# A change to a kernel

A Trainium2 kernel in raw Bass. Each change is traced through the code before it is run; then its result is given, and at the end why.

## The inputs

From the reference program:

~~~python
kernel_name = 'mk_perceiver_d2_seqx_r8_117eb7'
~~~

The reference program's inputs, by name, type and shape:

~~~text
x: float32 [2, 128, 128]
ctx_1024: float32 [2, 2048, 128]
mask_BxS2_ik0: int32 [2, 2048]
L0_xattn_Wq: float32 [128, 128]
L0_xattn_bq: float32 [128]
L0_xattn_Wk: float32 [128, 128]
L0_xattn_bk: float32 [128]
L0_xattn_Wv: float32 [128, 128]
L0_xattn_bv: float32 [128]
L0_xattn_Wo: float32 [128, 128]
L0_xattn_bo: float32 [128]
L0_attn_Wq: float32 [128, 128]
L0_attn_Wk: float32 [128, 128]
L0_attn_Wv: float32 [128, 128]
L0_attn_Wo: float32 [128, 128]
L0_ffn_Wr: float32 [128, 8]
L0_ffn_br: float32 [8]
L0_ffn_W1: float32 [8, 128, 512]
L0_ffn_b1: float32 [8, 512]
L0_ffn_W2: float32 [8, 512, 128]
L0_ffn_b2: float32 [8, 128]
L1_xattn_Wq: float32 [128, 128]
L1_xattn_Wkv: float32 [128, 256]
L1_xattn_Wproj: float32 [128, 128]
L1_xattn_bproj: float32 [128]
L1_attn_W_in: float32 [128, 512]
L1_attn_b_in: float32 [512]
L1_attn_conv_w: float32 [256, 1, 4]
L1_attn_conv_b: float32 [256]
L1_attn_W_bc: float32 [256, 512]
L1_attn_b_bc: float32 [512]
L1_attn_log_decay: float32 [256]
L1_attn_W_out: float32 [256, 128]
L1_attn_b_out: float32 [128]
L1_ffn_w_gate: float32 [512, 128]
L1_ffn_w_up: float32 [512, 128]
L1_ffn_w_down: float32 [128, 512]
~~~

## The kernel

This version passes the check below. Parts that the changes do not touch are left out, as marked.

~~~python
import concourse.bass as bass
from concourse import mybir
from contextlib import ExitStack
import numpy as np
ALU = mybir.AluOpType
ACT = mybir.ActivationFunctionType
AX = mybir.AxisListType
F32 = mybir.dt.float32
BF16 = mybir.dt.bfloat16
I32 = mybir.dt.int32
U32 = mybir.dt.uint32
P = 128
B = 2
H, DH = 16, 8
G = 4
J = H // G
CTX = 2048
NT = CTX // P
NS = 2
E, SLOTS, CAP = 8, 32, 20
HC = 4
EPS = 1e-5
SCALE = DH ** -0.5
NEG = -1e30
WARM = dict(A_greatest=5, A_second=2, C_route=8, start=17, A_q=4, A_norm=4, B_norm=4, C_norm=9, D_norm=8, E_conv=4, E_gate=2, E_norm=12)
ZEROED = 11
MAGIC = 1.5 * 2 ** 23
VG = H // G * 32 + DH
LAST = (1, 2, 3, 0)
def columns(**widths):
    at, out = 0, {}
    for name, w in widths.items():
        out[name] = (at, at + w)
        at += w
    return out, at
FIRST, FIRST_W = columns(wq=P, wk=P, wv=P, bq=1, bk=1, ctx=B * P)
CONST, CONST_W = columns(ident=P, causal=P, causalT=P, before=P, cos=P, sin=P, scaled=J, row=J, row16=J * G, slot=SLOTS, tile=1,
                         batch=B, expert=E)
CONSTB, CONSTB_W = columns(ident=P, causal=P, causalT=P, before=P)
SELF, SELF_W = columns(wq=P, wqs=P, wk=P, wks=P, wv=P, wo=P)
ROWS, ROWS_W = columns(bv=P, bo=P, br=E, bproj=P, bout=P, cb=P)
MOE, MOE_W = columns(wr=E, b1=E * HC, b2=2 * P)
CROSS, CROSS_W = columns(wq=P, wk=P, wv=P, wo=P)
SCAN, SCAN_W = columns(win=4 * P, bin=4, cw=8, cb=2, bbc=4, ld=2, wout=2 * P, wbc=8 * P)
FFN, FFN_W = columns(gate=4 * P, up=4 * P, down=4 * P)
def program(nc, d):
    with ExitStack() as ctx:
        def sb(name, shape, dt=F32):
            return ctx.enter_context(nc.sbuf_tensor(name, shape, dt))
        def ps(name, shape, dt=F32):
            return ctx.enter_context(nc.psum_tensor(name, shape, dt))
        made = {}
        def sem(name):
            if name not in made:
                made[name] = ctx.enter_context(nc.semaphore(name))
            return made[name]
        EACH = dict(qd=(0, 2, 3), kt=(0, 1, 3), kb=(0, 0, 0), mj=(0, 0, 0), os=(0, 0, 0), z=(0, 0, 0), att=(0, 0, 0), attT=(0, 0, 0),
                    at=(0, 0, 0), mq=(0, 2, 4), qb=(0, 0, 0), qs=(0, 4, 8), ks=(0, 4, 8),
                    ex=(0, 4, 8))
        def upto(p, name, n, unit=0):
            return n if unit >= B else EACH.get(name, (0, 2, 4))["ABD".index(p[0])] + n
        X = sb("X", [P, B, P])
# ... lines 63 to 75 left out
        def part(t, table, name):
            a, b = table[name]
            return t[:, a:b]
        def tile(t, b):
            return t[:, b * P:(b + 1) * P]
        ident = part(const, CONST, "ident")
        identb = part(constb, CONSTB, "ident")
        headed = part(const, CONST, "scaled")
# ... lines 84 to 95 left out
        QT = sb("QT", [P, B, P])
        KT = sb("KT", [P, B * NS, P])
        QB = sb("QB", [P, B, J, P])
        KB = sb("KB", [P, B * NS, J, P])
        rope = sb("rope", [P, 2, 2, P])
        VA = sb("VA", [P, B, G * VG])
        VB = sb("VB", [P, B, G * VG])
        oneg = sb("oneg", [P, G * 40])
        VX = sb("VX", [P, B * NS, H, 32])
        MX = sb("MX", [P, B, NS, G, J])
        R = sb("R", [P, B, G, 32])
        EX = sb("EX", [P, B, J, P])
        PX = sb("PX", [P, B * NS, G, J * P])
        OS = sb("OS", [P, B, G * P])
        RSUM = sb("RSUM", [P, B, H])
        MQ = sb("MQ", [P, B, 32])
        RC = sb("RC", [P, B, P])
        att = sb("att", [P, B, H, DH])
        AT = sb("AT", [P, B, P])
        blocks = PX[:, :, :, :].rearrange("p u g n -> p (u g n)").rearrange("p (a j k) -> p a j k", j=NS * J, k=P)
        PR = blocks[:, 0:4]
        PT = blocks[:, 4:8]
# ... lines 118 to 204 left out
        sh = sb("sh", [P, B])
        banks = ps("banks", [P, 8, 512])
        S = banks[:, 0:4, :]
        T = banks[:, 4:6, :]
        O = banks[:, 6, :]
        D = banks[:, 7, :]
        def bank(half, g):
            return banks[:, 4 * half + g, :]
        def quarter(t, g):
            return t[32 * g:32 * g + 32]
# ... lines 215 to 255 left out
        def _(e):
# ... lines 257 to 266 left out
            def power_both(n):
                e.wait_ge(sem("veps"), B * (n + 1))
                e.tensor_tensor(rstd[:, :], veps[:, :], neghalf[:, :], ALU.pow).then_inc(sem("rstd"), B)
            def power(n):
                for b in range(B):
                    e.wait_ge(sem("veps"), B * n + b + 1)
                    e.tensor_tensor(rstd[:, b:b + 1], veps[:, b:b + 1], neghalf[:, 0:1], ALU.pow).then_inc(sem("rstd"), 1)
            e.wait_ge(sem("pool_const"), 4)
            e.wait_ge(sem("const_in"), 16)
            def spread_queries(p, batches):
                for b in batches:
                    e.wait_ge(sem("qt"), upto(p, "qt", b + 1))
                    e.tensor_tensor(QB[:, b, :, :], QT[:, b, :].unsqueeze(1).to_broadcast([P, J, P]),
                                    headed.unsqueeze(2).to_broadcast([P, J, P]), ALU.mult).then_inc(sem("qb"), 1)
# ... lines 281 to 292 left out
            for m in range(3):
# ... lines 294 to 297 left out
                e.wait_ge(sem("w_round"), 3 * m + 1)
                e.tensor_scalar(wtmp[:, :], wtmp[:, :], MAGIC, 1.0, ALU.subtract, ALU.min).then_inc(sem("w_round"), 1)
                e.wait_ge(sem("w_round"), 3 * m + 2)
                e.tensor_scalar(wq3[:, m, :], wtmp[:, :], -1.0, None, ALU.max).then_inc(sem("w_round"), 1)
# ... lines 302 to 310 left out
        def _(e):
            e.dma_start(const[:, :], d["const"]).then_inc(sem("const_in"), 16)
            e.wait_ge(sem("const_in"), 16)
            e.activation(constb[:, :], const[:, 0:CONSTB_W], ACT.Copy).then_inc(sem("constb"), 1)
            def exps(p, u, half, order, bias=0.0):
                for k, g in enumerate(order):
                    e.wait_ge(sem(f"ks{u}"), upto(p, "ks", k + 1, u))
                    e.activation(PX[:, u, g, :], bank(half, g), ACT.Exp, bias=bias).then_inc(sem(f"ex{u}"), 1)
            def heads_out(p, b, source):
                e.wait_ge(sem("pv"), upto(p, "pv", b + 1))
                e.activation(OS[:, b, :], source, ACT.Copy).then_inc(sem("os"), 1)
            def heads_turned(p, b, source):
                e.wait_ge(sem("attT"), upto(p, "attT", b + 1))
                e.activation(AT[:, b, :], source, ACT.Copy).then_inc(sem("at"), 1)
            def attention(p):
                for b in range(B):
                    exps(p, b, b, range(G))
            def values_out(v, b, source):
                out = v[:, b, :].rearrange("p (g x) -> p g x", g=G)[:, :, 0:32 * J].rearrange("p g (j x) -> p g j x", j=J)
                e.activation(out[:, :, :, 0:DH], source.rearrange("p (g j d) -> p g j d", g=G, j=J), ACT.Copy)\
                    .then_inc(sem("va"), 1)
            def xn_transposed(n, b):
                e.wait_ge(sem("xn_t"), B * n + b + 1)
                e.activation(tile(xnT, b), T[:, b, 0:P], ACT.Copy).then_inc(sem("xnT"), 1)
            e.wait_ge(sem("A_k"), 1)
            e.activation(KT[:, 0:B, :].rearrange("p b k -> p (b k)"), O[:, 0:B * P], ACT.Identity,
                         bias=part(first, FIRST, "bk")).then_inc(sem("kt"), 1)
            e.wait_ge(sem("pool_zero"), ZEROED)
            for b in range(B):
# ... lines 340 to 343 left out
            for b in range(B):
                e.wait_ge(sem("A_q"), b + 1)
                e.activation(QT[:, b, :], T[:, b, P:2 * P], ACT.Identity,
                             bias=part(first, FIRST, "bq")).then_inc(sem("qt"), 1)
            attention("A_")
            for b in range(B):
                xn_transposed(1, b)
                e.wait_ge(sem("B_v"), b + 1)
                values_out(VB, b, T[:, b, P:2 * P])
            for j in range(J):
                e.wait_ge(sem("qt"), upto("B_", "qt", 2))
                last = e.activation(QB[:, 1, j, :], QT[:, 1, :], ACT.Copy, scale=headed[:, j:j + 1])
            last.then_inc(sem("qa"), 1)
            attention("B_")
            e.wait_ge(sem("D_k"), 1)
            e.activation(KT[:, :, :].rearrange("p t k -> p (t k)"), S[:, 0, :], ACT.Copy).then_inc(sem("kt"), 1)
            xn_transposed(2, 0)
            e.wait_ge(sem("D_v"), 1)
            for s in range(B * NS):
                e.activation(VX[:, s, :, 0:DH], S[:, 1, s * P:(s + 1) * P].rearrange("p (h d) -> p h d", d=DH),
                             ACT.Copy).then_inc(sem("va"), 1)
            xn_transposed(2, 1)
            e.wait_ge(sem("C_lg"), 1)
# ... lines 367 to 369 left out
            for b in range(B):
                e.wait_ge(sem("C_buf"), b + 1)
                e.activation(buf[:, :, b, :], T[:, b, 0:E * SLOTS].rearrange("p (e s) -> p e s", e=E),
                             ACT.Copy).then_inc(sem("C_bufs"), 1)
            e.wait_ge(sem("C_ct"), 1)
            e.activation(combT[:, :, :, :].rearrange("p b h t -> p (b h t)"), D[:, :], ACT.Copy).then_inc(sem("C_cts"), 1)
            def weight_sums():
                e.wait_ge(sem("late_in"), 32)
                for m in range(3):
                    if m:
                        e.wait_ge(sem("wabs"), m)
                    e.activation(wjunk[:, :], ffn[:, m * HC * P:(m + 1) * HC * P], ACT.Abs,
                                 accum_out=wabs[:, m:m + 1]).then_inc(sem("wabs"), 1)
            weight_sums()
            for i in range(4):
                e.wait_ge(sem("C_hb"), i + 1)
                t = hid[:, 2 * i:2 * i + 2, :, :]
                e.activation(t, t, ACT.Relu).then_inc(sem("C_h"), 1)
            e.wait_ge(sem("D_masks"), 1)
            e.activation(biasR[:, :, :].rearrange("p t k -> p (t k)"), T[:, 0, :], ACT.Copy).then_inc(sem("D_bias"), 1)
            e.activation(biasK[:, :], T[:, 1, 0:12], ACT.Copy).then_inc(sem("D_bias"), 1)
            for b in range(B):
                xn_transposed(3, b)
            for b in range(B):
                e.wait_ge(sem("D_q"), b + 1)
                e.activation(QT[:, b, :], T[:, b, P:2 * P], ACT.Copy).then_inc(sem("qt"), 1)
            many = e.value_load(most[0:1, 0:1], min_val=0, max_val=NT)
            e.wait_ge(sem("D_bias"), 2)
            exps("D_", 0, 0, range(G), biasK[:, 0:1])
            exps("D_", 1, 0, range(G), biasK[:, 1:2])
            heads_out("D_", 0, bank(0, 0))
            exps("D_", 2, 1, range(G), biasK[:, 2:3])
            exps("D_", 3, 0, LAST, biasK[:, 3:4])
# ... lines 403 to 405 left out
            with e.If(many > NS):
                for b in range(B):
# ... lines 408 to 414 left out
                    e.wait_ge(sem(f"g_attT{b}"), 1)
                    e.activation(AT[:, b, :], T[:, 1, 0:P], ACT.Copy).then_inc(sem("g_at"), 1)
            for b in range(B):
                xn_transposed(4, b)
# ... lines 419 to 427 left out
            e.wait_ge(sem("E_convp"), 1)
            e.activation(th[:, 1, :], T[:, 0, 0:B * P], ACT.Tanh, scale=0.5).then_inc(sem("E_th"), 1)
            e.wait_ge(sem("E_conv"), 1)
            e.activation(th[:, 0, :], conv[:, :, :].rearrange("p b t -> p (b t)"), ACT.Tanh,
                         scale=0.5).then_inc(sem("E_th"), 1)
            for b in range(B):
                e.wait_ge(sem("F_gate"), 2 * b + 1)
                e.wait_ge(sem("F_ch"), 1)
                e.activation(thf[:, b, :], S[:, 2 * b, :], ACT.Tanh, scale=ch[:, b:b + 1]).then_inc(sem("F_th"), 1)
            e.wait_ge(sem("F_hqt"), 1)
            e.activation(hqT[:, 0, :, :].rearrange("p h t -> p (h t)"),
                         T[:, 0, :].bitcast(BF16)[:, 0:HC * P], ACT.Copy).then_inc(sem("F_hqs"), 1)
        @block.vector
        def _(e):
            count = [0]
            def link(ins):
                count[0] += 1
                ins.then_inc(sem("dve_step"), 1)
                e.wait_ge(sem("dve_step"), count[0])
            def step(ins):
                count[0] += 1
                ins.then_inc(sem("dve_step"), 1)
                return count[0]
            def residual(p, b):
                source = S[:, b, 0:P] if p == "C_" else bank(b, 3)[:, 0:P]
                if p == "C_":
                    e.wait_ge(sem("C_out"), b + 1)
                else:
                    e.wait_ge(sem("out"), upto(p, "out", b + 1))
                link(e.tensor_tensor(X[:, b, :], X[:, b, :], source, ALU.add))
            def moments(b):
                link(e.bn_stats(stats[:, b, :], X[:, b, :]))
                link(e.bn_aggr(mv[:, b, :], stats[:, b, :]))
                e.tensor_scalar(veps[:, b:b + 1], mv[:, b, 1:2], EPS, None, ALU.add).then_inc(sem("veps"), 1)
            def normalise(n, b):
                e.wait_ge(sem("rstd"), B * n + b + 1)
                e.tensor_scalar(xn[:, b, :], X[:, b, :], mv[:, b, 0:1], rstd[:, b:b + 1], ALU.subtract,
                                ALU.mult).then_inc(sem("xn"), 1)
            def greatest(p, u, half, out):
                for k in range(2):
                    e.wait_ge(sem(f"qs{u}"), upto(p, "qs", 2 * k + 2, u))
                    last = e.tensor_reduce(out[:, 2 * k:2 * k + 2, :],
                                           banks[:, 4 * half + 2 * k:4 * half + 2 * k + 2, :].rearrange(
                                               "p g (j k) -> p g j k", j=J), AX.X, ALU.max, negate=True)
                    last.then_inc(sem(f"mx{u}"), 1)
            def shifts(p, b, source):
                e.wait_ge(sem("mt"), upto(p, "mt", b + 1))
                e.tensor_tensor(EX[:, b, :, :], source.unsqueeze(1).to_broadcast([P, J, P]),
                                rowed.unsqueeze(2).to_broadcast([P, J, P]), ALU.mult).then_inc(sem("sh"), 1)
            def normalised(p, b, source, scale_by=None):
                e.wait_ge(sem("z"), upto(p, "z", b + 1))
                z = source.rearrange("p (h r) -> p h r", h=H)
                link(e.reciprocal(RSUM[:, b, :], z[:, :, DH]))
                r = RSUM[:, b, :].unsqueeze(2).to_broadcast([P, H, DH])
                if scale_by is None:
                    e.tensor_tensor(att[:, b, :, :], z[:, :, 0:DH], r, ALU.mult).then_inc(sem("att"), 1)
                else:
                    e.scalar_tensor_tensor(att[:, b, :, :], z[:, :, 0:DH], scale_by[:, b:b + 1], r, ALU.mult,
                                           ALU.mult).then_inc(sem("att"), 1)
            def spread_queries(p, b):
                e.wait_ge(sem("qt"), upto(p, "qt", b + 1))
                e.tensor_tensor(QB[:, b, :, :], QT[:, b, :].unsqueeze(1).to_broadcast([P, J, P]),
                                headed.unsqueeze(2).to_broadcast([P, J, P]), ALU.mult).then_inc(sem("qd"), 1)
            def greatest_of_keys(p, b, halves):
                for k in halves:
                    e.wait_ge(sem(f"qs{b}"), upto(p, "qs", 2 * k + 2 if b == 0 else 4 - k, b))
                    e.tensor_reduce(R[:, b, 2 * k:2 * k + 2, 0:J * G],
                                    banks[:, 4 * b + 2 * k:4 * b + 2 * k + 2, :].rearrange("p g (c i) -> p g c i", i=32),
                                    AX.X, ALU.max, negate=True, apply_transpose=True).then_inc(sem(f"mx{b}"), 1)
            def shifts_of_keys(p, b, source):
                e.wait_ge(sem("mt"), upto(p, "mt", b + 1))
                e.tensor_reduce(MQ[:, b, :], source.rearrange("p (k i) -> p i k", k=G), AX.X, ALU.min)\
                    .then_inc(sem("mq"), 1)
                e.wait_ge(sem("mq"), upto(p, "mq", b + 1))
                e.tensor_tensor(EX[:, b, :, :].rearrange("p j (c i) -> p (j c) i", i=32),
                                MQ[:, b, :].unsqueeze(1).to_broadcast([P, J * G, 32]),
                                rowed16.unsqueeze(2).to_broadcast([P, J * G, 32]), ALU.mult).then_inc(sem("sh"), 1)
            def divided(p, b):
                e.wait_ge(sem("sum"), upto(p, "sum", b + 1))
                link(e.reciprocal(RC[:, b, :], bank(b, 1)[:, 0:P]))
                e.wait_ge(sem("pv"), upto(p, "pv", b + 1))
                e.tensor_tensor(AT[:, b, :], bank(b, 2)[:, 0:P], RC[:, b, :], ALU.mult).then_inc(sem("on"), 1)
            def attention(p, n, between=None, late=None, ahead=None):
                greatest_of_keys(p, 0, (0, 1))
                if late:
                    late()
                shifts_of_keys(p, 0, bank(1, 0)[:, 0:P])
                greatest_of_keys(p, 1, (1, 0))
                shifts_of_keys(p, 1, bank(0, 0)[:, 0:P])
                if between:
                    between()
                divided(p, 0)
                first_batch(p)
                normalise(n, 0)
                divided(p, 1)
                if ahead:
                    ahead(0)
                residual(p, 1)
                moments(1)
                if ahead:
                    ahead(1)
                normalise(n, 1)
            def first_batch(p):
                residual(p, 0)
                moments(0)
# ... lines 533 to 548 left out
            def second_batch(p, n, meanwhile=None):
                normalise(n, 0)
                residual(p, 1)
                moments(1)
                if meanwhile:
                    meanwhile()
                normalise(n, 1)
            e.wait_ge(sem("x_in"), 16)
            e.wait_ge(sem("const_in"), 16)
            def spread(p, t):
                e.tensor_tensor(KB[:, t, :, :], KT[:, t, :].unsqueeze(1).to_broadcast([P, J, P]),
                                headed.unsqueeze(2).to_broadcast([P, J, P]), ALU.mult).then_inc(sem("kb"), 1)
            def kept_tiles():
                e.wait_ge(sem("mask_in"), 16)
                link(e.tensor_scalar(keepm[:, :], mask[:, :], 0.0, None, ALU.not_equal))
                link(e.tensor_reduce(act32[:, :], keepm[:, :], AX.X, ALU.max))
                e.tensor_scalar(actv[:, :], part(const, CONST, "tile")[0:B * NT], act32[:, 0:1], None, ALU.mult).then_inc(sem("act"), 1)
                e.tensor_scalar(actb[:, :], part(const, CONST, "batch")[0:B * NT], act32[:, 0:1], None, ALU.mult).then_inc(sem("act"), 1)
            def kept_counts():
                e.wait_ge(sem("act_t"), 1)
                e.tensor_copy(lstin[:, :, :].rearrange("p b j -> p (b j)"), D[0:1, 0:B * NT])
                e.tensor_copy(cnti[:, :], D[0:1, B * NT:B * NT + B])
                e.tensor_reduce(most[:, :], D[0:1, B * NT:B * NT + B], AX.X, ALU.max)
                e.tensor_copy(cnt[:, :], D[:, B * NT:B * NT + B]).then_inc(sem("listed"), 1)
# ... lines 573 to 596 left out
            cs = const[:, CONST["cos"][0]:CONST["sin"][1]].rearrange("p (k t) -> p k t", k=2)
            def rotate(b, k):
                source = ((S[:, 0, :], S[:, 2, :]) if b == 0 else (O, D))[k]
                out = (KT, QT)[k][:, b, :]
                e.wait_ge(sem(("B_k", "B_q")[k]), b + 1)
                link(e.tensor_tensor(rope[:, k, :, :], source[:, 0:2 * P].rearrange("p (k t) -> p k t", k=2), cs, ALU.mult))
                e.tensor_tensor(out, rope[:, k, 0, :], rope[:, k, 1, :], ALU.add).then_inc(sem(("kt", "qt")[k]), 1)
            def ahead_of_B(k):
                rotate(0, k)
                if k:
                    spread_queries("B_", 0)
            def late_of_B():
                for k in range(2):
                    rotate(1, k)
            attention("A_", 1, between=tile_list, ahead=ahead_of_B)
            def weight_scales():
                e.wait_ge(sem("D_bias"), 2)
                link(e.tensor_scalar(wmean[:, :], biasK[:, 8:11], 1.0 / (HC * P * P), EPS, ALU.mult, ALU.max))
                e.reciprocal(wscale[:, :], wmean[:, :]).then_inc(sem("wscale"), 1)
            def decay_vector():
                e.wait_ge(sem("decay_exp"), 1)
                link(e.tensor_scalar(avec[:, 0:2], avec[:, 0:2], 1.0, None, ALU.add))
                e.reciprocal(avec[:, 2:4], avec[:, 0:2]).then_inc(sem("avec"), 1)
            def keys_of_D():
                for b in range(B):
                    for s in range(NS):
                        t = b * NS + s
                        e.wait_ge(sem("maskS_in"), 16 * B * NS)
                        link(e.tensor_scalar(keepS[:, t, :], maskS[:, t, :], 0.0, have[:, b, s:s + 1], ALU.not_equal,
                                             ALU.mult))
                        e.tensor_scalar(biasS[0:1, t, :], keepS[:, t, :], 1.0, -NEG, ALU.subtract, ALU.mult)\
                            .then_inc(sem("D_mask"), 1)
                e.wait_ge(sem("kt"), upto("D_", "kt", 1))
                for t in range(B * NS):
                    spread("D_", t)
            attention("B_", 2, late=late_of_B)
            e.wait_ge(sem("C_logits"), 1)
            L = S[:, 2, 0:B * E].rearrange("p (b e) -> p b e", b=B)
# ... lines 635 to 661 left out
            def over_slots(t, b):
                return t[:, b, :].unsqueeze(2).to_broadcast([P, E, SLOTS])
# ... lines 664 to 687 left out
            def general(b):
                n = e.value_load(cnti[0:1, b:b + 1], min_val=0, max_val=NT)
                e.memset(gm[:, :], NEG).then_inc(sem(f"g_kvs{b}"), 1)
                e.memset(gV[:, :, DH:DH + 1], 1.0)
                e.memset(gacc[:, :, :], 0.0).then_inc(sem(f"g_acc{b}"), 1)
                e.drain()
                with e.Fori(0, NT) as i:
                    with e.If(n > i):
                        e.wait_ge(sem(f"gmask_in{b}"), i * 16 + 16)
                        e.tensor_scalar(gkeep[:, :], gmask[:, :], 0.0, None, ALU.not_equal)
                        e.drain()
                        e.tensor_scalar(gbias[0:1, :], gkeep[:, :], 1.0, -NEG, ALU.subtract, ALU.mult)
                        e.wait_ge(sem(f"g_kv{b}"), i + 1)
                        e.tensor_tensor(gKB[:, :, :], T[:, 0, 0:P].unsqueeze(1).to_broadcast([P, J, P]),
                                        headed.unsqueeze(2).to_broadcast([P, J, P]), ALU.mult)
                        e.tensor_copy(gV[:, :, 0:DH], T[:, 0, P:2 * P].rearrange("p (h d) -> p h d", d=DH))\
                            .then_inc(sem(f"g_kvs{b}"), 1)
                        e.wait_ge(sem(f"g_scores{b}"), i + 1)
                        sc = S[:, :, :].rearrange("p g (j k) -> p (g j) k", j=J)
                        e.tensor_reduce(gmt[:, :], sc, AX.X, ALU.max)
                        e.drain()
                        e.tensor_tensor(gmn[:, :], gmt[:, :], gm[:, :], ALU.max)
                        e.drain()
                        e.tensor_tensor(gal[:, :], gm[:, :], gmn[:, :], ALU.subtract)
                        e.drain()
                        e.tensor_copy(gm[:, :], gmn[:, :])
                        e.tensor_tensor(PR[:, 0:2, :, :].rearrange("p a j k -> p (a j) k"), sc,
                                        gmn[:, :].unsqueeze(2).to_broadcast([P, H, P]), ALU.subtract)\
                            .then_inc(sem(f"g_shift{b}"), 1)
                        for half in range(2):
                            e.wait_ge(sem(f"g_t{b}"), 2 * i + (half + 1))
                            e.tensor_copy(PT[:, half, :, :].rearrange("p j k -> p (j k)"),
                                          T[:, :, :].rearrange("p a n -> p (a n)")).then_inc(sem(f"g_ts{b}"), 1)
                        e.tensor_tensor(gsc[:, :, :], gacc[:, :, :], gal[:, :].unsqueeze(2).to_broadcast([P, H, DH + 1]),
                                        ALU.mult)
                        e.drain()
                        e.wait_ge(sem(f"g_pv{b}"), i + 1)
                        e.tensor_tensor(gacc[:, :, :], gsc[:, :, :],
                                        S[:, 0, 0:H * (DH + 1)].rearrange("p (h d) -> p h d", h=H), ALU.add)\
                            .then_inc(sem(f"g_acc{b}"), 1)
                        e.drain()
                e.reciprocal(grd[:, :], gacc[:, :, DH])
                e.drain()
                e.scalar_tensor_tensor(att[:, b, :, :], gacc[:, :, 0:DH], nanf[:, b:b + 1],
                                       grd[:, :].unsqueeze(2).to_broadcast([P, H, DH]), ALU.mult, ALU.mult)\
                    .then_inc(sem(f"g_att{b}"), 1)
                e.drain()
            many = e.value_load(most[0:1, 0:1], min_val=0, max_val=NT)
            def joined(b):
                e.wait_ge(sem(f"mx{NS * b}"), upto("D_", "mx", 2, NS * b))
                e.wait_ge(sem(f"mx{NS * b + 1}"), upto("D_", "mx", 2, NS * b + 1))
                e.tensor_tensor(R[:, b, :, 0:J], MX[:, b, 0, :, :], MX[:, b, 1, :, :], ALU.min).then_inc(sem("D_mj"), 1)
# ... lines 740 to 760 left out
                    ins.then_inc(sem("E_conv"), 1)
# ... lines 762 to 769 left out
            def b_of(ct):
                e.wait_ge(sem("E_b"), ct + 1)
                return step(e.tensor_scalar(bT[:, ct, :], T[:, ct, 0:B * P], 0.5, bbc[:, ct:ct + 1], ALU.mult, ALU.add))
            def scan(ct, ready):
                e.wait_ge(sem("dve_step"), ready)
                return step(e.tensor_tensor_scan(st[:, ct, :], decay[:, ct, :, :].rearrange("p b t -> p (b t)"),
                                                 bT[:, ct, :], 0.0, ALU.mult, ALU.add))
            def gate(ct, ready):
                e.wait_ge(sem("dve_step"), ready)
                return step(e.scalar_tensor_tensor(thg[:, ct, :], thg[:, ct, :], 1.0, st[:, ct, :], ALU.add, ALU.mult))
            def output(ct, ready):
                e.wait_ge(sem("dve_step"), ready)
                e.wait_ge(sem("E_c"), ct + 1)
                e.scalar_tensor_tensor(gated[:, ct, :], (O, D)[ct][:, 0:B * P], bbc2[:, ct:ct + 1], thg[:, ct, :], ALU.add,
                                       ALU.mult).then_inc(sem("E_y"), 1)
# ... lines 785 to 792 left out
            def quantise(src, peak, factor, scale, tmp, out, done):
                link(e.tensor_scalar(factor, peak, EPS, 1.0 / 127.0, ALU.max, ALU.mult))
                link(e.reciprocal(scale, factor))
                rounded = [step(e.tensor_scalar(tmp[:, b, :], src[:, b, :], scale[:, b:b + 1], MAGIC, ALU.mult, ALU.add))
                           for b in range(B)]
                for b in range(B):
                    e.wait_ge(sem("dve_step"), rounded[b])
                    e.tensor_scalar(out[:, b, :], tmp[:, b, :], MAGIC, 127.0, ALU.subtract, ALU.min).then_inc(sem(done), 1)
# ... lines 801 to 835 left out
        def _(e):
            def mm(out, lhsT, rhs, start=True, stop=True):
                return e.matmul(out, lhsT, rhs, start=start, stop=stop, skip_group_check=True)
            def norm_t(n, b):
                e.wait_ge(sem("xn"), B * n + b + 1)
                e.transpose(T[:, b, 0:P], xn[:, b, :], ident).then_inc(sem("xn_t"), 1)
            def keep_warm(where, spare=S[:, 3, :]):
                for _ in range(WARM[where]):
                    mm(spare.rearrange("p (j k) -> p j k", j=J), onesb[:, :],
                       onesb[:, :].unsqueeze(1).to_broadcast([P, J, P]))
            def query_scores(p, b, t, half, groups):
                for g in groups:
                    last = e.matmul(bank(half, g), quarter(QT, g)[:, b, :],
                                    quarter(KB, g)[:, t, :, :].rearrange("p j k -> p (j k)"), start=False, stop=True,
                                    tile_position=(32 * g, 0), skip_group_check=True)
                    last.then_inc(sem(f"qs{t}"), 1)
            def key_scores(b, t, half, groups, first):
                for g in groups:
                    e.matmul(bank(half, g), quarter(KT, g)[:, t, :],
                             quarter(QB, g)[:, b, :, :].rearrange("p j k -> p (j k)"), start=first, stop=False,
                             tile_position=(32 * g, 0), skip_group_check=True)
            def subtract(p, b, t, half, groups):
                for g in groups:
                    e.matmul(bank(half, g), quarter(ones, g)[:, :],
                             quarter(EX, g)[:, b, :, :].rearrange("p j k -> p (j k)"), start=False, stop=True,
                             tile_position=(32 * g, 0), skip_group_check=True).then_inc(sem(f"ks{t}"), 1)
            def causal(half, g, name):
                mm(bank(half, g).rearrange("p (j k) -> p j k", j=J), identb,
                   part(constb, CONSTB, name).unsqueeze(1).to_broadcast([P, J, P]), stop=False)
            def values(p, b, out, v, units, groups):
                for g in groups:
                    for t in units:
                        e.wait_ge(sem(f"ex{t}"), upto(p, "ex", (LAST.index(g) if p == "D_" and t == 3 else g) + 1, t))
                    for j in range(J):
                        for t in units:
                            last = e.matmul(out[32 * j:32 * j + 32, g * P:(g + 1) * P], v[:, t, g * J + j, :],
                                            PX[:, t, g, j * P:(j + 1) * P], start=(t == units[0]), stop=(t == units[-1]),
                                            tile_position=(0, 32 * j), skip_group_check=True)
                return last
            def turn_heads(p, b, out):
                e.wait_ge(sem("os"), upto(p, "os", b + 1))
                for g in range(G):
                    last = e.transpose(out[:, g * P:(g + 1) * P], OS[:, b, g * P:(g + 1) * P], ident)
                last.then_inc(sem("z"), 1)
            def turn_back(p, b, out):
                e.wait_ge(sem("att"), upto(p, "att", b + 1))
                e.transpose(out[:, 0:P], att[:, b, :, :].rearrange("p h d -> p (h d)"), ident).then_inc(sem("attT"), 1)
            def project(p, b, wo, brow):
                out = bank(b, 3)[:, 0:P]
                if brow is not None:
                    mm(out, ones[0:1, :], brow, stop=False)
                e.wait_ge(sem("at"), upto(p, "at", b + 1))
                mm(out, AT[:, b, :], wo, start=(brow is None)).then_inc(sem("out"), 1)
            def greatest_turned(p, b, out):
                e.transpose(out[:, 0:P], R[:, b, :, :].rearrange("p g r -> p (g r)"), ident).then_inc(sem("mt"), 1)
            def scores(p, b, groups):
                for g in groups:
                    e.matmul(bank(b, g), quarter(KT, g)[:, b, :], quarter(QB, g)[:, b, :, :].rearrange("p j k -> p (j k)"),
                             start=False, stop=False, tile_position=(32 * g, 0), skip_group_check=True)\
                        .then_inc(sem(f"qs{b}"), 1)
            def sums(p, b, g):
                e.wait_ge(sem(f"ex{b}"), upto(p, "ex", max(g + 1, 2), b))
                for j in range(J):
                    last = e.matmul(bank(b, 1)[32 * j:32 * j + 32, 0:P], oneg[:, 32 * g:32 * g + 32],
                                    PX[:, b, g, j * P:(j + 1) * P], start=(g == 0), stop=(g == G - 1),
                                    tile_position=(0, 32 * j), skip_group_check=True)
                if g == G - 1:
                    last.then_inc(sem("sum"), 1)
            def weigh(p, b, v, g):
                e.wait_ge(sem(f"ex{b}"), upto(p, "ex", max(g + 1, 3), b))
                for j in range(J):
                    last = e.matmul(bank(b, 2)[32 * j:32 * j + 32, 0:P], v[:, b, 32 * (g * J + j):32 * (g * J + j) + 32],
                                    PX[:, b, g, j * P:(j + 1) * P], start=(g == 0), stop=(g == G - 1),
                                    tile_position=(0, 32 * j), skip_group_check=True)
                if g == G - 1:
                    last.then_inc(sem("pv"), 1)
            def bias_of_projection(b, brow):
                if brow is not None:
                    mm(bank(b, 3)[:, 0:P], ones[0:1, :], brow, stop=False)
            def project_heads(p, b, wo, brow):
                e.wait_ge(sem("on"), upto(p, "on", b + 1))
                mm(bank(b, 3)[:, 0:P], AT[:, b, :], wo, start=(brow is None)).then_inc(sem("out"), 1)
            def attention(p, v, wo, brow, late=None, ahead=None, beside=None):
                e.wait_ge(sem("qd"), upto(p, "qd", 1))
                scores(p, 0, range(G))
                if late:
                    late()
                else:
                    e.wait_ge(sem("qd"), upto(p, "qd", 2))
                scores(p, 1, range(1, G))
                keep_warm("A_greatest", bank(1, 0))
                e.wait_ge(sem("mx0"), upto(p, "mx", 2, 0))
                greatest_turned(p, 0, bank(1, 0))
                e.wait_ge(sem("mq"), upto(p, "mq", 1))
                causal(1, 0, "causalT")
                scores(p, 1, (0,))
                e.wait_ge(sem("sh"), upto(p, "sh", 1))
                subtract(p, 0, 0, 0, range(G))
                e.wait_ge(sem("ex0"), upto(p, "ex", 1, 0))
                keep_warm("A_second", bank(0, 0))
                e.wait_ge(sem("mx1"), upto(p, "mx", 2, 1))
                greatest_turned(p, 1, bank(0, 0))
                e.wait_ge(sem("va"), upto(p, "va", B))
                for g in range(2):
                    sums(p, 0, g)
                e.wait_ge(sem("sh"), upto(p, "sh", 2))
                subtract(p, 1, 1, 1, range(G))
                for g in range(2, G):
                    sums(p, 0, g)
                for g in range(G):
                    weigh(p, 0, v, g)
                bias_of_projection(0, brow)
                for g in range(2):
                    sums(p, 1, g)
                for g in range(2):
                    weigh(p, 1, v, g)
                project_heads(p, 0, wo, brow)
                for g in range(2, G):
                    sums(p, 1, g)
                for g in range(2, G):
                    weigh(p, 1, v, g)
                bias_of_projection(1, brow)
                if ahead:
                    ahead()
                project_heads(p, 1, wo, brow)
                if beside:
                    beside()
# ... lines 963 to 975 left out
            for b in range(B):
                e.wait_ge(sem("xnT"), b + 1)
                mm(T[:, b, P:2 * P], part(first, FIRST, "wq"), tile(xnT, b)).then_inc(sem("A_q"), 1)
            e.wait_ge(sem("constb"), 1)
            e.wait_ge(sem("act"), 2)
            mm(D[0:1, 0:B * NT], actv[:, :], ident[0:B * NT, 0:B * NT])
            mm(D[:, B * NT:B * NT + B], ones[0:B * NT, :], actb[:, :]).then_inc(sem("act_t"), 1)
            e.wait_ge(sem("va"), upto("A_", "va", B))
            for g in range(G):
                causal(0, g, "causalT")
            e.wait_ge(sem("qt"), upto("A_", "qt", B))
            e.wait_ge(sem("kt"), upto("A_", "kt", 1))
            for g in range(1, G - 1):
                causal(1, g, "causalT")
# ... lines 990 to 992 left out
            def projection_of_B(b, k):
                out = ((S[:, 0, :], S[:, 2, :]) if b == 0 else (O, D))[k]
                for m, w in enumerate((("wk", "wks"), ("wq", "wqs"))[k]):
                    last = mm(out[:, m * P:(m + 1) * P], part(selfw, SELF, w), tile(xnT, b))
                last.then_inc(sem(("B_k", "B_q")[k]), 1)
            def values_of_B(b):
                mm(T[:, b, P:2 * P], tile(xnT, b), part(selfw, SELF, "wv")).then_inc(sem("B_v"), 1)
            def ahead_of_B():
                keep_warm("A_norm", bank(0, 1))
                norm_t(1, 0)
                e.wait_ge(sem("xnT"), B + 1)
                projection_of_B(0, 0)
            def beside_B():
                projection_of_B(0, 1)
                values_of_B(0)
                for g in (1, 3):
                    causal(0, g, "causalT")
                e.wait_ge(sem("kt"), upto("B_", "kt", 1))
                causal(0, 0, "causalT")
                e.wait_ge(sem("qt"), upto("B_", "qt", 1))
                causal(0, 2, "causalT")
            def late_of_B():
                norm_t(1, 1)
                e.wait_ge(sem("xnT"), 2 * B)
                projection_of_B(1, 0)
                projection_of_B(1, 1)
                values_of_B(1)
                e.wait_ge(sem("va"), upto("B_", "va", B))
                causal(1, 1, "causalT")
                e.wait_ge(sem("kt"), upto("B_", "kt", 2))
                causal(1, 2, "causalT")
                e.wait_ge(sem("qt"), upto("B_", "qt", 2))
                causal(1, 3, "causalT")
                e.wait_ge(sem("qa"), 1)
            def ahead_of_C():
                e.wait_ge(sem("ctxS_in"), 16 * B * NS)
                mm(S[:, 0, :], part(cross, CROSS, "wk"), ctxS[:, :, :].rearrange("p s k -> p (s k)")).then_inc(sem("D_k"), 1)
                norm_t(2, 0)
                for s in range(B * NS):
                    last = mm(S[:, 1, s * P:(s + 1) * P], ctxS[:, s, :], part(cross, CROSS, "wv"))
                last.then_inc(sem("D_v"), 1)
            attention("A_", VA, woA[:, :], part(rows, ROWS, "bo"), ahead=ahead_of_B, beside=beside_B)
            attention("B_", VB, part(selfw, SELF, "wo"), None, late=late_of_B, ahead=ahead_of_C)
# ... lines 1036 to 1059 left out
            e.wait_ge(sem("C_bufs"), 2)
            e.wait_ge(sem("kt"), upto("D_", "kt", 1))
            e.wait_ge(sem("va"), upto("D_", "va", B * NS))
            for i in range(4):
                e.wait_ge(sem(f"w1_in{i}"), 16)
# ... lines 1065 to 1089 left out
            for b in range(B):
                e.wait_ge(sem("C_ys"), b + 1)
                for h in range(2):
                    last = mm(S[:, b, 0:P], combT[:, b, h, :], ysb[:, b, h, :], start=(h == 0), stop=(h == 1))
                last.then_inc(sem("C_out"), 1)
            keep_warm("C_norm")
            e.wait_ge(sem("D_bias"), 2)
            for b in range(B):
                norm_t(3, b)
            for b in range(B):
                e.wait_ge(sem("xnT"), 3 * B + b + 1)
                mm(T[:, b, P:2 * P], part(cross, CROSS, "wq"), tile(xnT, b)).then_inc(sem("D_q"), 1)
            many = e.value_load(most[0:1, 0:1], min_val=0, max_val=NT)
            def general(b):
                n = e.value_load(cnti[0:1, b:b + 1], min_val=0, max_val=NT)
                with e.Fori(0, NT) as i:
                    with e.If(n > i):
                        e.wait_ge(sem(f"gctx_in{b}"), i * 16 + 16)
                        e.wait_ge(sem(f"g_acc{b}"), i + 1)
                        mm(T[:, 0, 0:P], part(cross, CROSS, "wk"), gctx[:, :])
                        mm(T[:, 0, P:2 * P], gctx[:, :], part(cross, CROSS, "wv")).then_inc(sem(f"g_kv{b}"), 1)
                        e.wait_ge(sem(f"g_kvs{b}"), i + 2)
                        for g in range(G):
                            mm(S[:, g, :].rearrange("p (j k) -> p j k", j=J), onesb[:, :],
                               gbias[:, :].unsqueeze(1).to_broadcast([P, J, P]), stop=False)
                            last = e.matmul(S[:, g, :], quarter(QT, g)[:, b, :],
                                            quarter(gKB, g)[:, :, :].rearrange("p j k -> p (j k)"), start=False,
                                            stop=True, tile_position=(32 * g, 0), skip_group_check=True)
                        last.then_inc(sem(f"g_scores{b}"), 1)
                        e.wait_ge(sem(f"g_exp{b}"), i + 1)
                        for half in range(2):
                            if half:
                                e.wait_ge(sem(f"g_ts{b}"), 2 * i + 1)
                            for k in range(8):
                                last = e.transpose(T[:, k // 4, (k % 4) * P:(k % 4 + 1) * P], PR[:, half, k, :], ident)
                            last.then_inc(sem(f"g_t{b}"), 1)
                        e.wait_ge(sem(f"g_ts{b}"), 2 * i + 2)
                        for h in range(H):
                            last = mm(S[:, 0, h * (DH + 1):(h + 1) * (DH + 1)], PT[:, h // 8, h % 8, :], gV[:, h, :])
                        last.then_inc(sem(f"g_pv{b}"), 1)
                e.wait_ge(sem(f"g_att{b}"), 1)
                e.transpose(T[:, 1, 0:P], att[:, b, :, :].rearrange("p h d -> p (h d)"), ident).then_inc(sem(f"g_attT{b}"), 1)
                e.wait_ge(sem("g_at"), b + 1)
            def kept_query(b, t, half, groups):
                e.wait_ge(sem("kb"), upto("D_", "kb", t + 1))
                for g in groups:
                    e.matmul(bank(half, g).rearrange("p (j k) -> p j k", j=J), onesb[32 * g:32 * g + 1, :],
                             biasR[32 * g:32 * g + 1, t, :].unsqueeze(1).to_broadcast([1, J, P]), start=True, stop=False,
                             tile_position=(32 * g, 0), skip_group_check=True)
                query_scores("D_", b, t, half, groups)
            e.wait_ge(sem("qt"), upto("D_", "qt", 1))
            kept_query(0, 0, 0, range(G))
            e.wait_ge(sem("qt"), upto("D_", "qt", B))
            kept_query(0, 1, 1, range(G))
            e.wait_ge(sem("D_mj"), 1)
            greatest_turned("D_", 0, bank(0, 3))
            e.wait_ge(sem("qb"), upto("D_", "qb", B))
            key_scores(0, 0, 0, range(G - 1), True)
            kept_query(1, 2, 1, range(G))
            e.wait_ge(sem("sh"), upto("D_", "sh", 1))
            subtract("D_", 0, 0, 0, range(G - 1))
            key_scores(0, 0, 0, (G - 1,), True)
            subtract("D_", 0, 0, 0, (G - 1,))
            for k, pair in enumerate(((0, 1), (2, 3))):
                e.wait_ge(sem("mx2"), upto("D_", "mx", k + 1, 2))
                kept_query(1, 3, 1, pair)
                e.wait_ge(sem("ex0"), upto("D_", "ex", 2 * k + 2, 0))
                key_scores(0, 1, 0, pair, True)
                subtract("D_", 0, 1, 0, pair)
            e.wait_ge(sem("va"), upto("D_", "va", B * NS))
            values("D_", 0, bank(0, 0), VX, (0, 1), range(G)).then_inc(sem("pv"), 1)
            e.wait_ge(sem("D_mj"), 2)
            greatest_turned("D_", 1, bank(1, 3))
            key_scores(1, 2, 1, range(G - 1), True)
            e.wait_ge(sem("sh"), upto("D_", "sh", 2))
            subtract("D_", 1, 2, 1, range(G - 1))
            key_scores(1, 2, 1, (G - 1,), True)
# ... lines 1167 to 1176 left out
            values("D_", 1, bank(1, 0), VX, (2, 3), LAST[2:]).then_inc(sem("pv"), 1)
# ... lines 1178 to 1190 left out
            for ct in (1, 0, 2, 3):
                mm(S[:, ct, 0:B * P], tile(win, ct), xnT[:, :]).then_inc(sem("E_u" if ct < 2 else "E_g"), 1)
            e.wait_ge(sem("scan_const"), 6)
            for b in range(B):
# ... lines 1195 to 1246 left out
    def put(name, value):
        a, b = CONST[name]
        c[:, a:b] = value
# ... lines 1250 to 1267 left out
    def pack(table, width, parts, n=P):
        out = np.zeros((n, width), np.float32)
        for name, v in parts.items():
            a, b = table[name]
            out[:, a:b] = v
        return out
    def tiles(w, n):
        return w.reshape(n, P, -1).transpose(1, 0, 2).reshape(P, -1)
    def heads(w):
        return w.reshape(G, J, DH, P).transpose(1, 0, 2, 3).reshape(P, P)
    def cols(v, n):
        return v.reshape(n, P).T
# ... lines 1280 to 1310 left out
def kernel(**inputs):
    import concourse.bacc as bacc
    from concourse.bass_utils import run_bass_kernel_spmd
    nc = bacc.Bacc("TRN2", target_bir_lowering=False, num_devices=1)
    arrays = {f"in_{k}": v for k, v in layout({k: np.asarray(v) for k, v in inputs.items()}).items()}
    d = {k[3:]: nc.dram_tensor(k, v.shape, mybir.dt.from_np(v.dtype), kind="ExternalInput").ap()
         for k, v in arrays.items()}
    d["out"] = nc.dram_tensor("out_0", (B, P, P), F32, kind="ExternalOutput").ap()
    program(nc, d)
    r = run_bass_kernel_spmd(nc, [arrays], core_ids=[0])
    return r.results[0]["out_0"]
~~~

## The check

Each version is built for the chip and then run in the instruction-level simulator with its race detector on. The run must end, and the outputs must be finite and agree with the reference within bounds. A version can fail by a data race, a semaphore race, a deadlock, NaN or inf, wrong values, a read of memory that it has not written, or a refusal by the build. The simulator fills memory that was never written with NaN and refuses most reads of bytes that still belong to an earlier tile.

## Change 1, to the kernel above

~~~diff
--- before.py
+++ after.py
@@ -22,7 +22,7 @@
 EPS = 1e-5
 SCALE = DH ** -0.5
 NEG = -1e30
-WARM = dict(A_greatest=5, A_second=2, C_route=8, start=17, A_q=4, A_norm=4, B_norm=4, C_norm=9, D_norm=8, E_conv=4, E_gate=2, E_norm=12)
+WARM = dict(A_greatest=5, A_second=4, C_route=7, B_keys=3, B_queries=3, C_first=2, C_second=3, C_third=4, D_greatest=6,  start=17, A_q=4, A_norm=4, B_norm=6, C_norm=7, D_norm=8, E_conv=4, E_gate=2, E_norm=12)
 ZEROED = 11
 MAGIC = 1.5 * 2 ** 23
 VG = H // G * 32 + DH
@@ -350,10 +350,6 @@
                 xn_transposed(1, b)
                 e.wait_ge(sem("B_v"), b + 1)
                 values_out(VB, b, T[:, b, P:2 * P])
-            for j in range(J):
-                e.wait_ge(sem("qt"), upto("B_", "qt", 2))
-                last = e.activation(QB[:, 1, j, :], QT[:, 1, :], ACT.Copy, scale=headed[:, j:j + 1])
-            last.then_inc(sem("qa"), 1)
             attention("B_")
             e.wait_ge(sem("D_k"), 1)
             e.activation(KT[:, :, :].rearrange("p t k -> p (t k)"), S[:, 0, :], ACT.Copy).then_inc(sem("kt"), 1)
@@ -390,7 +386,6 @@
             e.activation(biasK[:, :], T[:, 1, 0:12], ACT.Copy).then_inc(sem("D_bias"), 1)
             for b in range(B):
                 xn_transposed(3, b)
-            for b in range(B):
                 e.wait_ge(sem("D_q"), b + 1)
                 e.activation(QT[:, b, :], T[:, b, P:2 * P], ACT.Copy).then_inc(sem("qt"), 1)
             many = e.value_load(most[0:1, 0:1], min_val=0, max_val=NT)
@@ -490,7 +485,7 @@
                                 headed.unsqueeze(2).to_broadcast([P, J, P]), ALU.mult).then_inc(sem("qd"), 1)
             def greatest_of_keys(p, b, halves):
                 for k in halves:
-                    e.wait_ge(sem(f"qs{b}"), upto(p, "qs", 2 * k + 2 if b == 0 else 4 - k, b))
+                    e.wait_ge(sem(f"qs{b}"), upto(p, "qs", 4 - k if b and p == "A_" else 2 * k + 2, b))
                     e.tensor_reduce(R[:, b, 2 * k:2 * k + 2, 0:J * G],
                                     banks[:, 4 * b + 2 * k:4 * b + 2 * k + 2, :].rearrange("p g (c i) -> p g c i", i=32),
                                     AX.X, ALU.max, negate=True, apply_transpose=True).then_inc(sem(f"mx{b}"), 1)
@@ -510,9 +505,11 @@
             def attention(p, n, between=None, late=None, ahead=None):
                 greatest_of_keys(p, 0, (0, 1))
                 if late:
-                    late()
+                    late(0)
                 shifts_of_keys(p, 0, bank(1, 0)[:, 0:P])
-                greatest_of_keys(p, 1, (1, 0))
+                if late:
+                    late(1)
+                greatest_of_keys(p, 1, (0, 1) if late else (1, 0))
                 shifts_of_keys(p, 1, bank(0, 0)[:, 0:P])
                 if between:
                     between()
@@ -605,9 +602,10 @@
                 rotate(0, k)
                 if k:
                     spread_queries("B_", 0)
-            def late_of_B():
-                for k in range(2):
-                    rotate(1, k)
+            def late_of_B(k):
+                rotate(1, k)
+                if k:
+                    spread_queries("B_", 1)
             attention("A_", 1, between=tile_list, ahead=ahead_of_B)
             def weight_scales():
                 e.wait_ge(sem("D_bias"), 2)
@@ -919,31 +917,47 @@
                 e.wait_ge(sem("qd"), upto(p, "qd", 1))
                 scores(p, 0, range(G))
                 if late:
-                    late()
+                    late(0)
+                    e.wait_ge(sem("mx0"), upto(p, "mx", 2, 0))
+                    greatest_turned(p, 0, bank(1, 0))
+                    late(1)
+                    e.wait_ge(sem("mq"), upto(p, "mq", 1))
+                    keep_warm("B_keys", bank(1, 0))
+                    causal(1, 0, "causalT")
+                    e.wait_ge(sem("sh"), upto(p, "sh", 1))
+                    subtract(p, 0, 0, 0, range(G))
+                    late(2)
+                    e.wait_ge(sem("qd"), upto(p, "qd", 2))
+                    scores(p, 1, range(G))
                 else:
                     e.wait_ge(sem("qd"), upto(p, "qd", 2))
-                scores(p, 1, range(1, G))
-                keep_warm("A_greatest", bank(1, 0))
-                e.wait_ge(sem("mx0"), upto(p, "mx", 2, 0))
-                greatest_turned(p, 0, bank(1, 0))
-                e.wait_ge(sem("mq"), upto(p, "mq", 1))
-                causal(1, 0, "causalT")
-                scores(p, 1, (0,))
-                e.wait_ge(sem("sh"), upto(p, "sh", 1))
-                subtract(p, 0, 0, 0, range(G))
+                    scores(p, 1, range(1, G))
+                    keep_warm("A_greatest", bank(1, 0))
+                    e.wait_ge(sem("mx0"), upto(p, "mx", 2, 0))
+                    greatest_turned(p, 0, bank(1, 0))
+                    e.wait_ge(sem("mq"), upto(p, "mq", 1))
+                    causal(1, 0, "causalT")
+                    scores(p, 1, (0,))
+                    e.wait_ge(sem("sh"), upto(p, "sh", 1))
+                    subtract(p, 0, 0, 0, range(G))
+                e.wait_ge(sem("va"), upto(p, "va", B))
                 e.wait_ge(sem("ex0"), upto(p, "ex", 1, 0))
                 keep_warm("A_second", bank(0, 0))
+                soon = G if late else 2
+                for g in range(soon):
+                    sums(p, 0, g)
                 e.wait_ge(sem("mx1"), upto(p, "mx", 2, 1))
                 greatest_turned(p, 1, bank(0, 0))
-                e.wait_ge(sem("va"), upto(p, "va", B))
-                for g in range(2):
-                    sums(p, 0, g)
+                if late:
+                    for g in range(G):
+                        weigh(p, 0, v, g)
                 e.wait_ge(sem("sh"), upto(p, "sh", 2))
                 subtract(p, 1, 1, 1, range(G))
-                for g in range(2, G):
-                    sums(p, 0, g)
-                for g in range(G):
-                    weigh(p, 0, v, g)
+                if not late:
+                    for g in range(soon, G):
+                        sums(p, 0, g)
+                    for g in range(G):
+                        weigh(p, 0, v, g)
                 bias_of_projection(0, brow)
                 for g in range(2):
                     sums(p, 1, g)
@@ -1011,19 +1025,22 @@
                 causal(0, 0, "causalT")
                 e.wait_ge(sem("qt"), upto("B_", "qt", 1))
                 causal(0, 2, "causalT")
-            def late_of_B():
+            def late_of_B(k):
+                if k == 1:
+                    e.wait_ge(sem("va"), upto("B_", "va", B))
+                    causal(1, 1, "causalT")
+                    e.wait_ge(sem("kt"), upto("B_", "kt", 2))
+                    causal(1, 2, "causalT")
+                    return
+                if k == 2:
+                    e.wait_ge(sem("qt"), upto("B_", "qt", 2))
+                    causal(1, 3, "causalT")
+                    return
                 norm_t(1, 1)
                 e.wait_ge(sem("xnT"), 2 * B)
                 projection_of_B(1, 0)
                 projection_of_B(1, 1)
                 values_of_B(1)
-                e.wait_ge(sem("va"), upto("B_", "va", B))
-                causal(1, 1, "causalT")
-                e.wait_ge(sem("kt"), upto("B_", "kt", 2))
-                causal(1, 2, "causalT")
-                e.wait_ge(sem("qt"), upto("B_", "qt", 2))
-                causal(1, 3, "causalT")
-                e.wait_ge(sem("qa"), 1)
             def ahead_of_C():
                 e.wait_ge(sem("ctxS_in"), 16 * B * NS)
                 mm(S[:, 0, :], part(cross, CROSS, "wk"), ctxS[:, :, :].rearrange("p s k -> p (s k)")).then_inc(sem("D_k"), 1)
@@ -1096,9 +1113,10 @@
             e.wait_ge(sem("D_bias"), 2)
             for b in range(B):
                 norm_t(3, b)
-            for b in range(B):
+                keep_warm("C_first")
                 e.wait_ge(sem("xnT"), 3 * B + b + 1)
                 mm(T[:, b, P:2 * P], part(cross, CROSS, "wq"), tile(xnT, b)).then_inc(sem("D_q"), 1)
+                keep_warm(("C_second", "C_third")[b])
             many = e.value_load(most[0:1, 0:1], min_val=0, max_val=NT)
             def general(b):
                 n = e.value_load(cnti[0:1, b:b + 1], min_val=0, max_val=NT)
@@ -1141,6 +1159,8 @@
             kept_query(0, 0, 0, range(G))
             e.wait_ge(sem("qt"), upto("D_", "qt", B))
             kept_query(0, 1, 1, range(G))
+            e.wait_ge(sem("mx0"), upto("D_", "mx", 2, 0))
+            keep_warm("D_greatest", bank(0, 0))
             e.wait_ge(sem("D_mj"), 1)
             greatest_turned("D_", 0, bank(0, 3))
             e.wait_ge(sem("qb"), upto("D_", "qb", B))
~~~

### Trace

**Step 1. The diff in order.**
- `WARM`: new counts and keys `B_keys`, `B_queries`, `C_first`, `C_second`, `C_third`, `D_greatest`.
- ScalarE: the four QB[:,1] copies, their `qt` wait and the `qa` increment go. The D loops over `xnT` and QT merge.
- VectorE: the `qs` threshold is keyed on `A_`; `late` takes an index; batch 1 of B reads halves (0,1); `spread_queries("B_", 1)` raises `qd`.
- TensorE attention: B splits `late` in three; the `va` wait and `sums` move earlier; in B all of `sums(0)` and `weigh(0)` move before the `sh` wait.
- TensorE D: norm and query matmul are interleaved with warm matmuls into bank 3; `D_greatest` writes bank 0 after an `mx0` wait.

**Step 2. Names and operands.** Every `WARM` key that a printed line uses exists; `B_queries` is unused. `keep_warm` multiplies `onesb` into a whole 512-column fp32 bank, as its existing calls do. No SBUF or PSUM allocation grows. `qa` loses both its printed increment and its printed wait.

**Step 3. Is the `qd` count right?** The table gives `qd=(0,2,3)`. A makes 2, `ahead_of_B(1)` makes 3, `late_of_B(1)` makes 4. TensorE waits for 2+1=3 before `scores(p, 0, ...)` and 2+2=4 before `scores(p, 1, range(G))`. The D base of 3 is now one low, but the printed D code waits on `qb` and `kb`, never on `qd`. The count agrees.

**Step 4. Who writes QB[:,1] and QT[:,1]?** `rotate(1, 1)` writes QT[:,1] and makes `qt` 2+2=4. The spread waits `upto("B_", "qt", 2)`=4 on the same increments, so the same-engine read is fenced. The old reader of QB[:,1] is A's `scores(p, 1, ...)`; VectorE has waited `qs1` of 3 and 4 for it in A. In D, Pool's QB write waits `qt` of D, raised by ScalarE after `D_q`, which TensorE issues after B's scores. That chain covers the removed copies.

**Step 5. ScalarE without the removed `qt` wait.** Its next work is `exps`, each behind `ks`. The later KT write waits `D_k`, which TensorE raises after it waited `kt` 3 and read KT. The order remains.

**Step 6. Bank 4 in B.** bank(1,0) is T[:,0]. ScalarE copies VB batch 0 out of T[:,0,P:2P]. Formerly `va` stood before `greatest_turned(p, 0, bank(1, 0))`; now it stands in `late(1)`, after it. Can the transpose collide with that read? `late(0)` contains `e.wait_ge(sem("xnT"), 2 * B)`. `xnT`=4 comes from `xn_transposed(1, 1)`, which follows `values_out(VB, 0, ...)` on ScalarE. The Trainium skill's PSUM page calls the ScalarE queue strict FIFO and says an increment attached to an engine instruction fires on completion. Under that order the bank 4 read is over. The batch 1 read is in bank 5, and `causal(1, 1)` still follows `va`. The `xnT` line closes the question.

**Step 7. The rest of bank 4.** VectorE reads the turned maxima and raises `mq` to 3. TensorE waits `upto("B_","mq",1)`=3, then runs three warm matmuls and `causal(1, 0)`. Both use start=True, so neither stale data nor bits survive. Scores then accumulate with start=False.

**Step 8. Banks 6 and 7.** `rotate(1,0)` reads bank 6 and raises `kt` to 3 (1 from A, then 2, 3); `causal(1,2)` waits 3. `rotate(1,1)` reads bank 7 and raises `qt` to 4; `causal(1,3)` waits 4. Before that TensorE writes only banks 4, 5, 6 and 0 to 3.

**Step 9. Can B deadlock?** VectorE: maxima(0), rotate(1,0), shifts(0), rotate(1,1), spread, maxima(1). TensorE: late(0) raises `B_k` and `B_q` to 2 before it waits `mx0`=4; it raises `mt` before waiting `kt`. VectorE therefore reaches rotate(1,0), then shifts. `sh` frees subtract, then `qt` and `qd` arrive from VectorE without further TensorE work. `va` needs only `xn_t` and `B_v`, both issued in late(0) or earlier. No cycle appears.

**Step 10. Maxima thresholds.** A batch 1 scores run 1,2,3,0: k=1 waits 3 (groups 1,2,3), k=0 waits 4. B batch 1 scores run 0,1,2,3: k=0 waits 2 beyond the base and reads banks 4 and 5; k=1 waits 4 and reads 6 and 7. Each read follows its writes, and TensorE is by then in other banks.

**Step 11. The moved sums and weights.** `A_second` overwrites bank 0 after `ex0` shows group 0 read. `sums` waits for at least 2 exponentials before writing bank 1; group 3 waits for all 4. `weigh` waits for at least 3 before writing bank 2. `greatest_turned(1)` writes bank 0 after `mx1`; VectorE reads it while TensorE writes bank 2. `divided(0)` reads bank 1 only after `sum` and bank 2 only after `pv`. In A, `soon` is 2, groups 2 and 3 follow the subtraction, and every group runs once. `ex0` needs only `ks0`, whose subtraction is already issued. VA is made before A's exponentials, so the earlier `va` wait cannot block them.

**Step 12. After B.** `ahead_of_C` writes bank 0 after `sh` 2, thus after the `mq` read, and bank 1 after `on` 1, which follows `divided(0)`. Both waits remain.

**Step 13. The D query loop.** Batch 0: `xn_t` 7, warm into bank 3, `xnT` 7, `D_q` 1. ScalarE copies bank 4 while TensorE's batch 1 transpose writes bank 5. Bank 5's `biasK` reader is covered by `D_bias` 2. Batch 1 repeats with 8, 8 and 2, and ScalarE's merged loop has the same sequence, so neither waits ahead of the other. Bank 3 already takes `C_norm`'s matmuls, printed just before; the residual reads banks 0 and 1. `kept_query` restarts bank 3 with start=True. Part of the normalisation (`both_batches`) is left out; no printed line ties `xn` for batch 1 to `D_q`.

**Step 14. `D_greatest`.** Does it destroy unread scores in bank 0? `upto("D_","mx",2,0)`=6, and `greatest` raises `mx0` once per half; `joined` waits the same value. At 6, banks 0 to 3 are read. ScalarE has no exponential pending there, because no `ks0` of D exists yet. `key_scores(0, 0, 0, range(G - 1), True)` later restarts bank 0, and `greatest_turned` goes to bank 3. The wait is met by `kept_query(0,0,...)`, already issued.

**Step 15. Weighing.** The riskiest new access is the bank 4 transpose ahead of the `va` wait; `e.wait_ge(sem("xnT"), 2 * B)` together with ScalarE's order closes it. Counts, banks and start flags agree elsewhere. The forecast is a pass, with some doubt left by the unseen lines.

Verdict before the run: it passes the check (chance of passing: 87 in 100).

### Result

The version passed the check. It also gave the right result on a Trainium2 chip.

## Why change 1 passed

A near version failed with a data race:

~~~text
PsumBankConflict: PSUM bank conflict (core 0): DVE READ(banks) and the earlier PE WRITE(banks) both use PSUM bank 7, partitions 0-31, and nothing orders them: the earlier instruction is PE instruction #175 and engine DVE is only synchronized with PE instructions through #174.
Prior Instruction I-1344 :  PE Matmult out=[dt.float32@banks_set+3584:[[4096, 128], [1, 512]]] in=[dt.float32@QB_set+98816:[[1024, 32], [1, 512]], dt.float32@KT_set+49280:[[512, 32], [1, 128]]] start_tensor_calc=False stop_tensor_calc=False tile_size=(32, 128) tile_position=(96, 0)  update:S[qs1]++1
[cut]
~~~

From that version to this one:

~~~diff
--- before.py
+++ after.py
@@ -486,5 +486,5 @@
             def greatest_of_keys(p, b, halves):
                 for k in halves:
-                    e.wait_ge(sem(f"qs{b}"), upto(p, "qs", 2 * k + 2 if b == 0 else 4 - k, b))
+                    e.wait_ge(sem(f"qs{b}"), upto(p, "qs", 4 - k if b and p == "A_" else 2 * k + 2, b))
                     e.tensor_reduce(R[:, b, 2 * k:2 * k + 2, 0:J * G],
                                     banks[:, 4 * b + 2 * k:4 * b + 2 * k + 2, :].rearrange("p g (c i) -> p g c i", i=32),
@@ -510,5 +510,5 @@
                 if late:
                     late(1)
-                greatest_of_keys(p, 1, (1, 0))
+                greatest_of_keys(p, 1, (0, 1) if late else (1, 0))
                 shifts_of_keys(p, 1, bank(0, 0)[:, 0:P])
                 if between:
~~~

The riskiest place is the batch 1 maximum in B. The change makes TensorE issue `scores(p, 1, range(G))`, in group order 0, 1, 2, 3, where the parent issued `range(1, G)` and then `(0,)`. `qs1` counts finished groups without naming them, so each threshold must match the order.

The near version kept `4 - k` and the halves `(1, 0)`. With B's base of 4, k=1 waited for 7, which is met by groups 0, 1 and 2, yet it reads banks 6 and 7. The message names exactly that: a DVE read of bank 7 against PE #175, a matmul at `tile_position=(96, 0)` (group 3) with `update:S[qs1]++1`, while DVE is synchronized only through #174.

Here `2 * k + 2` with `(0, 1) if late else (1, 0)` waits for 6 before banks 4 and 5 and for 8 before banks 6 and 7. A keeps `4 - k`; its order 1, 2, 3, 0 has finished groups 1, 2 and 3 at a count of 3. The same order protected B in the parent.

The counting rule comes from the code. The skill's PSUM page and the message both require two engines on one bank and quadrant to be ordered.

The trace in hindsight. Step 10 decided it: it recounted both orders against both thresholds.

Step 8 is false in "Before that TensorE writes only banks 4, 5, 6 and 0 to 3": `projection_of_B(1, 1)` in `late(0)` writes `D`, bank 7. Its conclusion stands, because that product is what `rotate(1, 1)` reads before raising `qt` to 4, and `causal(1, 3)` waits for 4.

Steps 11 (where VA is made) and 14 (the D call of `greatest`) lean on left-out lines. The pass settles these for the simulator, and the right result on the chip agrees. Step 6, on the bank 4 transpose ahead of the `va` wait, is borne out, though no run removed its `xnT` wait.

To carry over. When a change reorders matmuls that raise one shared semaphore, recount for every waiting read which banks are finished at its threshold, and check that the order of the reads and their thresholds moved together.
